# A change to a kernel

A Trainium2 kernel in raw Bass. Each change is traced through the code before it is run; then its result is given, and at the end why.

## The inputs

The reference program's inputs, by name, type and shape:

~~~text
x: float32 [4, 512, 512]
ctx_1024: float32 [4, 512, 256]
L0_xattn_in_proj_w: float32 [512, 256]
L0_xattn_conv_w: float32 [512, 1, 4]
L0_xattn_conv_b: float32 [512]
L0_xattn_x_proj_w: float32 [48, 512]
L0_xattn_dt_proj_w: float32 [512, 16]
L0_xattn_dt_proj_b: float32 [512]
L0_xattn_A_log: float32 [512, 16]
L0_xattn_D: float32 [512]
L0_ffn_gate_w: float32 [16, 512]
L0_ffn_sgate_w: float32 [1, 512]
L0_ffn_w13: float32 [16, 704, 512]
L0_ffn_w2: float32 [16, 512, 352]
L0_ffn_shared_gate_up_w: float32 [2816, 512]
L0_ffn_shared_down_w: float32 [512, 1408]
L1_xattn_in_proj_w: float32 [512, 256]
L1_xattn_conv_w: float32 [512, 4]
L1_xattn_conv_b: float32 [512]
L1_xattn_x_proj_w: float32 [48, 512]
L1_xattn_dt_proj_w: float32 [512, 16]
L1_xattn_dt_proj_b: float32 [512]
L1_xattn_A_log: float32 [512, 16]
L1_xattn_D: float32 [512]
L1_ffn_w_gate: float32 [2048, 512]
L1_ffn_w_up: float32 [2048, 512]
L1_ffn_w_down: float32 [512, 2048]
~~~

## The kernel

This version passes the check below. Parts that the changes do not touch are left out, as marked.

~~~python
import concourse.bass as bass
from concourse import mybir
from contextlib import ExitStack
F32 = mybir.dt.float32
F16 = mybir.dt.float16
BF16 = mybir.dt.bfloat16
I32 = mybir.dt.int32
U32 = mybir.dt.uint32
ALU = mybir.AluOpType
ACT = mybir.ActivationFunctionType
AX = mybir.AxisListType
ds = bass.ds
P = 128
B, L, H = 4, 512, 512
T = B * L
TT = T // P
DM = 256
DI, NS, DC, DR = 512, 16, 4, 16
KC = DI // P
HC = KC // 2
HK = H // P
E, TOPK, IE = 16, 4, 352
# ... lines 23 to 33 left out
R = 4
# ... lines 35 to 38 left out
STEPS = 2 * NS
# ... lines 40 to 42 left out
class Mem:
    def __init__(self, nc, ctx, tag):
        self.nc, self.ctx, self.tag, self.sems = nc, ctx, tag, []
    def sb(self, name, shape, dt=F32):
        return self.ctx.enter_context(self.nc.sbuf_tensor(f"{self.tag}_{name}", shape, dt))
    def ps(self, name, shape, dt=F32):
        return self.ctx.enter_context(self.nc.psum_tensor(f"{self.tag}_{name}", shape, dt))
    def sem(self, name):
        self.sems.append(self.ctx.enter_context(self.nc.semaphore(f"{self.tag}_{name}")))
        return self.sems[-1]
    def clear(self):
        with self.nc.Block() as block:
            @block.sync
            def _(sp):
# ... lines 57 to 65 stand in the diff
        self.w_x = m.sb("w_x", [P, KC, 96 + DR])
        self.w_up = m.sb("w_up", [P, DI])
        self.cw = m.sb("cw", [P, KC, DC])
        self.cb = m.sb("cb", [P, KC])
        self.db = m.sb("db", [P, KC])
        self.alog = m.sb("alog", [P, KC, NS])
        self.A = m.sb("A", [P, KC, NS])
        self.Dv = m.sb("Dv", [P, KC])
        self.ident = m.sb("ident", [P, P])
        self.U = m.sb("U", [P, dbl, KC, L])
        self.dlt = m.sb("dlt", [P, dbl, KC, L])
# ... lines 77 to 83 stand in the diff
        if alone:
            self.diagD = m.sb("diagD", [P, KC, P])
            self.pair = m.sb("pair", [P, 2, HC, L])
        if not alone:
            self.acc = self.hs[:, 0:2, :, :].rearrange("p a b t -> p (a b) t")
            self.tmp = self.hs[:, 2:4, :, :].rearrange("p a b t -> p (a b) t")
# ... lines 90 to 99 stand in the diff
        self.a_neg = m.sem("a_neg")
        self.diag_rdy = m.sem("diag_rdy")
        self.in_rdy = m.sem("in_rdy")
# ... lines 103 to 109 left out
        self.ar_rdy = m.sem("ar_rdy")
        self.e_rdy = m.sem("e_rdy")
        self.t_rdy = m.sem("t_rdy")
# ... lines 113 to 120 stand in the diff
        self.prod_done = m.sem("prod_done")
        self.acc_done = m.sem("acc_done")
        self.pair_done = m.sem("pair_done")
        self.sum_done = m.sem("sum_done")
        self.y_init = m.sem("y_init")
        self.y_out = m.sem("y_out")
        self.y_dram = m.sem("y_dram")
    def load(self, sp):
        d, l = self.d, self.l
        for dst, src in [(self.ident[:], d["ident"]), (self.sel[:], d["sel"]),
# ... lines 131 to 137 left out
    def load_ctx(self, sp, b):
        if b:
            sp.wait_ge(self.in_rdy, KC * b)
        sp.dma_start(self.cx[:], self.d["ctxT"].rearrange("(k p) n -> p k n", p=P)[:, :, b * L:(b + 1) * L])\
          .then_inc(self.cx_in, 16)
    def store_y(self, sp, y_ssm, b):
        if self.alone:
            sp.wait_ge(self.y_out, 2 * b + 2)
        else:
            sp.wait_ge(self.acc_done, (b + 1) * STEPS + R)
        sp.dma_start(y_ssm[b * L:(b + 1) * L, :].rearrange("(k p) n -> p k n", p=P),
                     self.U[:, b % self.dbl, :, :]).then_inc(self.y_dram, 16)
    def pe_start(self, pe):
        if self.alone:
            pe.sem_inc(self.sum_done, 1)
        pe.wait_ge(self.loaded, 160)
    def pe_in(self, pe, b, c):
        nc, g = self.nc, b * KC + c
        pe.wait_ge(self.cx_in, 16 * (b + 1))
        if c >= 2:
            pe.wait_ge(self.conv_v, 3 * (g - 1))
# ... lines 159 to 165 stand in the diff
        mm.then_inc(self.in_rdy, 1)
    def pe_x(self, pe, b):
        pe.wait_ge(self.u_rdy, b + 1)
        for c in range(KC):
            mm = self.nc.tensor.matmul(self.pw[0][0:96 + DR, :], self.w_x[:, c, :], self.U[:, b % self.dbl, c, :],
                                       start=(c == 0), stop=(c == KC - 1))
        mm.then_inc(self.xp_rdy, 1)
    def pe_dt(self, pe, b, c):
        pe.wait_ge(self.dts_rdy, b + 1)
        if c == 1:
            pe.wait_ge(self.bc_split, 5 * (b + 1))
        if c >= 2:
# ... lines 178 to 202 stand in the diff
        nc = self.nc
        act.wait_ge(self.loaded, 160)
# ... lines 205 to 211 stand in the diff
        act.wait_ge(self.in_rdy, b * KC + c + 1)
        if b:
            act.wait_ge(self.d_step, 3 * b)
            if not self.alone:
                act.wait_ge(self.acc_done, b * STEPS + R)
        self.nc.scalar.activation(self.acc[:, c, :], self.pw[c % 2][:], ACT.Identity,
                                  bias=self.cb[:, c:c + 1], scale=self.cw[:, c, DC - 1:DC]).then_inc(self.conv_a, 1)
    def act_u(self, act, b):
        act.wait_ge(self.conv_v, 3 * KC * (b + 1))
        if b >= self.dbl:
            act.wait_ge(self.y_dram, 16 * (b - self.dbl + 1))
        self.nc.scalar.activation(self.U[:, b % self.dbl, :, :], self.acc, ACT.Silu).then_inc(self.u_rdy, 1)
    def act_dt(self, act, b):
        act.wait_ge(self.xp_rdy, b + 1)
        self.nc.scalar.copy(self.low[96:96 + DR, :], self.pw[0][96:96 + DR, :]).then_inc(self.dts_rdy, 1)
    def act_z(self, act, b, c):
# ... lines 228 to 230 left out
        nc.scalar.activation(self.acc[:, c, :], self.pw[(c + 1) % 2][:], ACT.Abs, bias=self.db[:, c:c + 1])
        nc.scalar.activation(self.dlt[:, b % self.dbl, c, :], self.pw[(c + 1) % 2][:], ACT.Relu,
                             bias=self.db[:, c:c + 1]).then_inc(self.ar_rdy, 1)
    def act_e(self, act, b):
        act.wait_ge(self.ar_rdy, (b + 1) * KC)
        self.nc.scalar.activation(self.acc, self.acc, ACT.Exp, scale=-1.0).then_inc(self.e_rdy, 1)
# ... lines 237 to 249 stand in the diff
            ex = nc.scalar.activation(self.dA[:, q, k, 1:L], self.dlt[:, b % self.dbl, c, 1:L], ACT.Exp,
                                      scale=self.A[:, c, ds(n, 1)])
        ex.then_inc(self.exp_rdy, 1)
# ... lines 253 to 259 stand in the diff
        dve.wait_ge(self.loaded, 160)
        for c in range(KC if self.alone else 0):
# ... lines 262 to 268 stand in the diff
        dve.wait_ge(self.conv_a, g + 1)
        for t in range(1, DC):
            if t > 1:
                dve.wait_ge(self.conv_v, 3 * g + t - 1)
            self.nc.vector.scalar_tensor_tensor(
                out=acc[:, c, t:L], in0=self.pw[c % 2][:, 0:L - t], scalar=cw[:, c, DC - 1 - t:DC - t],
                in1=acc[:, c, t:L], op0=ALU.mult, op1=ALU.add).then_inc(self.conv_v, 1)
    def dve_split(self, dve, b):
        V, q, part, rest, ps = self.nc.vector, 5 * b, self.bc3[:, b % self.dbl, :], self.low[64:96, :], self.pw[0]
        dve.wait_ge(self.xp_rdy, b + 1)
        V.tensor_copy(part, ps[0:96, :]).then_inc(self.bc_split, 1)
        dve.wait_ge(self.bc_split, q + 1)
        V.tensor_tensor(rest, ps[64:96, :], part[64:96, :], ALU.subtract).then_inc(self.bc_split, 1)
        V.tensor_tensor(part[32:64, :], ps[32:64, :], part[32:64, :], ALU.subtract).then_inc(self.bc_split, 1)
# ... lines 283 to 292 left out
    def dve_delta(self, dve, b):
        V, D_ = self.nc.vector, self.dlt[:, b % self.dbl, :, :]
        dve.wait_ge(self.q_rdy, b + 1)
        V.tensor_tensor(D_, D_, self.acc, ALU.add).then_inc(self.d_step, 1)
        dve.wait_ge(self.d_step, 3 * b + 1)
        dve.wait_ge(self.ln_rdy, b + 1)
        V.tensor_tensor(D_, D_, self.tmp, ALU.add).then_inc(self.d_step, 1)
        dve.wait_ge(self.d_step, 3 * b + 2)
        V.tensor_tensor(self.du[:, b % self.dbl, :, :], D_, self.U[:, b % self.dbl, :, :], ALU.mult)\
# ... lines 302 to 318 stand in the diff
        if self.alone:
            pool.sem_inc(self.pair_done, 2)
        else:
            pool.sem_inc(self.acc_done, R)
    def pool_pair(self, pool, p, j):
        pool.wait_ge(self.prod_done, 2 * p + 2 + R)
        if not isinstance(p, int) or p:
            pool.wait_ge(self.sum_done, p)
        self.nc.gpsimd.tensor_tensor(self.pair[:, j // 2, :, :], self.hs[:, j, :, :], self.hs[:, j + 1, :, :],
                                     ALU.add).then_inc(self.pair_done, 1)
    def pool_y_init(self, pool, b):
        U = self.U[:, b % self.dbl, :, :]
        pool.wait_ge(self.d_step, 3 * (b + 1))
        self.nc.gpsimd.tensor_tensor(U, U, self.Dv[:].unsqueeze(2).to_broadcast([P, KC, L]), ALU.mult)\
            .then_inc(self.y_init, 1)
        pool.wait_ge(self.y_init, b + 1)
    def pool_add(self, pool, b, half, s, j):
        Y = self.U[:, b % self.dbl, half * HC:(half + 1) * HC, :]
        pool.wait_ge(self.prod_done, s + 1 + R)
        pool.wait_ge(self.acc_done, s + R)
# ... lines 339 to 352 stand in the diff
        whi = m.sb("whi", [P, 2, CW], F16)
        wlo = m.sb("wlo", [P, 2, CW], F16)
# ... lines 355 to 360 left out
        with nc.Block() as block:
            @block.sync
            def _(sp):
                S.load(sp)
                S.load_ctx(sp, 0)
                def w_load(k, i):
                    sp.dma_start(wst[:, k, :], d["w_all"][:, ds(i * (2 * CW) + k * CW, CW)]).then_inc(w_in[k], 16)
                def w_store(k, i, n):
                    sp.wait_ge(lo_rdy, n)
                    sp.dma_start(d["w_hi"][:, ds(i * (2 * CW) + k * CW, CW)], whi[:, k, :]).then_inc(w_out[k], 16)
                    sp.dma_start(d["w_lo"][:, ds(i * (2 * CW) + k * CW, CW)], wlo[:, k, :]).then_inc(w_out[k], 16)
# ... lines 372 to 383 left out
                sp.wait_ge(S.y_dram, 16 * B)
            @block.tensor
            def _(pe):
                S.pe_start(pe)
                def prologue(b, at):
                    if at == 0 or at == 3:
                        for c in range(2):
                            S.pe_in(pe, b, c + (2 if at else 0))
                    if at == 7:
                        S.pe_x(pe, b)
                    if at == 9 or at == 11:
                        for c in range(2):
                            S.pe_dt(pe, b, c + (2 if at == 11 else 0))
# ... lines 397 to 422 stand in the diff
                for b in range(B):
# ... lines 424 to 430 stand in the diff
                def prologue(b, at):
                    for c in range(2):
                        if at == 1 or at == 4:
                            S.act_conv(act, b, c + (2 if at == 4 else 0))
                        if at == 4 and c == 1 and b + 1 < B:
                            S.load_ctx(act, b + 1)
                        if at == 10 or at == 12:
                            S.act_z(act, b, c + (2 if at == 12 else 0))
                    if at == 6:
                        S.act_u(act, b)
                    if at == 8:
                        S.act_dt(act, b)
                    if at == 12:
                        S.act_e(act, b)
                    if at == 14:
                        S.act_ln(act, b)
                def hi(k, i):
                    act.wait_ge(w_in[k], 16 * i + 16)
                    if not isinstance(i, int) or i:
                        act.wait_ge(w_out[k], 32 * i)
                    nc.scalar.activation(whi[:, k, :], wst[:, k, :], ACT.Copy, scale=WS).then_inc(hi_rdy, 1)
                def scan(b, half):
# ... lines 453 to 459 stand in the diff
                                S.store_y(act, y_ssm, b - 1)
                        if n % 2 == 0:
                            hi(n // 2, s0 // R)
                        if b + 1 < B:
# ... lines 464 to 470 stand in the diff
                                prologue(b + 1, n + R)
# ... lines 472 to 478 stand in the diff
                    prologue(0, at)
                for b in range(B):
                    scan(b, 0)
                    scan(b, 1)
                S.act_y(act, B - 1, 1)
                S.store_y(act, y_ssm, B - 1)
            @block.vector
            def _(dve):
                S.dve_start(dve)
                def prologue(b, at):
                    if at == 2 or at == 5:
                        for c in range(2):
                            S.dve_conv(dve, b, c + (2 if at == 5 else 0))
                    if at == 8:
                        S.dve_split(dve, b)
                    if at == 13:
                        S.dve_t(dve, b)
                    if at == 15:
                        S.dve_delta(dve, b)
                def lo(k, i):
                    dve.wait_ge(hi_rdy, 2 * i + (k + 1))
                    if not isinstance(i, int) or i:
                        dve.wait_ge(w_out[k], 32 * i)
                    nc.vector.scalar_tensor_tensor(out=wlo[:, k, :], in0=wst[:, k, :], scalar=WS, in1=whi[:, k, :],
                                                   op0=ALU.mult, op1=ALU.subtract).then_inc(lo_rdy, 1)
                def scan(b, half):
                    s0, p0 = b * STEPS + half * NS, (b * STEPS + half * NS) // 2
                    dve.wait_ge(S.d_step, 3 * (b + 1))
                    for n in range(R):
                        S.dve_step(dve, b, half, s0 + n, p0 + n // 2, n)
                        if n % 2:
                            lo(n // 2, s0 // R)
                        if b + 1 < B:
                            prologue(b + 1, n + R * half)
                    if half:
                        for n in range(R, NS):
                            S.dve_step(dve, b, half, s0 + n, p0 + n // 2, n % R)
                            if n % 2:
                                lo(n % R // 2, (s0 + n) // R)
                            if b + 1 < B:
                                prologue(b + 1, n + R)
# ... lines 520 to 543 left out
def gate(nc, l, d, X, y_ssm, r):
    with ExitStack() as ctx:
        m = Mem(nc, ctx, f"gate{l}")
        ident = m.sb("ident", [P, P])
# ... lines 548 to 562 left out
        y_in = [m.sem(f"y_in{i}") for i in range(B)]
# ... lines 564 to 579 left out
        with nc.Block() as block:
            @block.sync
            def _(sp):
                sp.dma_start(ident[:], d["ident"]).then_inc(loaded, 16)
# ... lines 584 to 592 left out
            def _(dve):
# ... lines 594 to 602 left out
                nc.vector.scalar_tensor_tensor(out=nmr[:, 0, :], in0=mv[:, :, 0], scalar=-1.0, in1=rstd[:, 0, :],
                                               op0=ALU.mult, op1=ALU.mult).then_inc(ln_rdy, 1)
# ... lines 605 to 618 left out
                def layernorm(b):
# ... lines 620 to 623 left out
                    nc.vector.scalar_tensor_tensor(out=nmr[:, 1, own], in0=r["mv"][:, own, 0], scalar=-1.0,
                                                   in1=rstd[:, 1, own], op0=ALU.mult, op1=ALU.mult).then_inc(ln_rdy, 1)
                    dve.wait_ge(ln_rdy, b + 2)
                    for c in range(KC):
# ... lines 628 to 631 left out
                        nc.vector.tensor_scalar(xn[:, i % 4, :], X[:, i, :], rstd[:, 1, i:i + 1], nmr[:, 1, i:i + 1],
                                                ALU.mult, ALU.add).then_inc(xn_rdy, 1)
# ... lines 634 to 641 left out
            def _(act):
# ... lines 643 to 656 left out
                def evac(b):
                    for c in range(KC):
# ... lines 659 to 662 left out
                        nc.scalar.copy(xT[:, i % 4, :, :], pn[i % 2][:]).then_inc(xT_rdy, 1)
                if l == 0:
# ... lines 665 to 671 left out
                    nc.scalar.copy(r["logit"][:], plog[:, :, 0:E + 1]).then_inc(lg_out, 1)
            @block.gpsimd
            def _(pool):
                for i in range(TT):
                    pool.wait_ge(y_in[i // KC], 16)
                    pool.wait_ge(g_rdy, i + 1)
                    nc.gpsimd.tensor_tensor(Y[:, i, :], Y[:, i, :], G[:, i, :], ALU.mult).then_inc(yg_rdy, 1)
            @block.tensor
            def _(pe):
# ... lines 681 to 690 left out
                def router(b):
# ... lines 692 to 699 left out
                    for t in range(KC):
                        i = b * KC + t
                        pe.wait_ge(xT_rdy, i + 1)
                        for k in range(HK):
                            mm = nc.tensor.matmul(plog[:, i, 0:E + 1], xT[:, i % 4, k, :], wr[:, k, :],
                                                  start=(k == 0), stop=(k == HK - 1))
                        mm.then_inc(lg_rdy, 1)
# ... lines 707 to 714 left out
def routing(nc, d, r):
    with ExitStack() as ctx:
# ... lines 717 to 762 left out
        with nc.Block() as block:
# ... lines 764 to 776 left out
            def _(dve):
# ... lines 778 to 786 left out
                V.tensor_tensor(ex[:], logit, mx[:].unsqueeze(2).to_broadcast([P, TT, E]), ALU.subtract).then_inc(mx_rdy, 1)
# ... lines 788 to 820 left out
                for k in range(TOPK):
                    q = V.tensor_tensor(oh[:, k, :, :], oh[:, k, :, :], base[:], ALU.mult)
# ... lines 823 to 832 left out
                for g in range(TT * TOPK):
# ... lines 834 to 837 left out
                    V.tensor_scalar(ohs[:, g % 4, :], col[:, 0:NSTEP], stf[:, i, k:k + 1], tok[:, i:i + 1],
                                    ALU.is_equal, ALU.mult).then_inc(oh_rdy, 1)
                own(V.tensor_tensor(scm[:], start[0:1, :].unsqueeze(1).to_broadcast([1, NSTEP, E]),
                                    col[0:1, 0:NSTEP].unsqueeze(2).to_broadcast([1, NSTEP, E]), ALU.is_le))
# ... lines 842 to 844 left out
                own(V.tensor_tensor(scm[:], scm[:], turn[:].unsqueeze(1).to_broadcast([1, NSTEP, E]), ALU.mult))
# ... lines 846 to 861 left out
                    nc.tensor.matmul(pi[:], ohp[:, g % 4, :], ohs[:, g % 4, :], start=(g == 0),
                                     stop=(g == G - 1)).then_inc(oh_used, 1)
# ... lines 864 to 870 stand in the diff
        xg = m.sb("xg", [P, 2, H])
        ist = m.sb("ist", [P, 2], U32)
# ... lines 873 to 880 left out
        px = m.ps("px", [P, HK, P])
        ph = m.ps("ph", [P, 3, P])
        pg = m.ps("pg", [P, IE])
        pu = m.ps("pu", [P, IE])
        py = m.ps("py", [P, H])
# ... lines 886 to 905 left out
        PRO = 4
        PER = PRO + STEPS
        assert B * PER == NALL
        def halves(eng, one, b, h):
            g0, s0 = b * PER + PRO + h * NS, b * STEPS + h * NS
            change = g0 + R - 2 < NA <= g0 + NS - 3
# ... lines 912 to 919 left out
        with nc.Block() as block:
            @block.sync
            def _(sp):
                S.load(sp)
                S.load_ctx(sp, 0)
                for n in range(NEX):
                    e = E + n if n < NSH else n - NSH
                    if n >= WR:
                        f = sp.value_load(r["first"][0:1, n - WR + 1:n - WR + 2], min_val=1, max_val=NALL)
                        sp.wait_ge(y_rdy, f)
                        sp.sem_inc(w_free, 1)
# ... lines 931 to 935 left out
                    sp.sem_inc(w_rdy, 1)
                sp.wait_ge(S.y_dram, 16 * B)
            @block.gpsimd
            def _(pool):
                S.pool_start(pool)
                def fetch(g, j):
                    nc.gpsimd.tensor_copy(ist[:, j:j + 1], r["idx"][:, ds(g, 1)]).then_inc(ix_rdy, 1)
                    pool.wait_ge(ix_rdy, g + 1)
                    pool.sem_inc(ix_seen, 1)
# ... lines 945 to 952 left out
                for b in range(B):
                    def one(half, g, g2, s, p, n, j, routed):
# ... lines 955 to 958 left out
                        if not (isinstance(n, int) and s == b * STEPS):
                            last = 0 if isinstance(n, int) and n == 0 else half
# ... lines 961 to 972 left out
            def _(pe):
# ... lines 974 to 984 left out
                def down(g):
# ... lines 986 to 989 left out
                    for q, (_, n) in enumerate(ICH):
                        for z, (ht, W) in enumerate(((hth, Wh), (hth, Wl), (htl, Wh))):
                            mm = nc.tensor.matmul(py[:], ht[0:n, q, :], w_of(W, w, n, o + q * H, H),
                                                  start=(q == 0 and z == 0), stop=(q == 2 and z == 2))
                    mm.then_inc(y_rdy, 1)
# ... lines 995 to 1001 left out
                def up(g):
                    w = slot_of(g)
                    n = pe.value_load(r["tab"][0:1, 0, ds(g, 1)], min_val=1, max_val=NEX)
                    pe.wait_ge(xl_rdy, g + 1)
                    pe.wait_ge(w_rdy, n)
                    for k in range(HK):
                        for xt, W, z in ((xth, Wh, 0), (xth, Wl, 1), (xtl, Wh, 2)):
                            for ps, o in ((pg, 0), (pu, IE)):
                                mm = nc.tensor.matmul(ps[:], xt[:, k, :], w_of(W, w, P, k * 2 * IE + o, IE),
                                                      start=(k == 0 and z == 0), stop=(k == HK - 1 and z == 2))
                    mm.then_inc(gu_rdy, 1)
                def down_before(g):
                    if not isinstance(g, int) or g >= 2:
                        down(g - 2)
                def second(g):
                    if not isinstance(g, int) or g >= 1:
# ... lines 1018 to 1020 left out
                for b in range(B):
# ... lines 1022 to 1038 left out
                            S.pe_dt(pe, b, 2)
                            S.pe_dt(pe, b, 3)
                    def one(h, g, g2, s, p, n, j, routed):
# ... lines 1042 to 1050 stand in the diff
                h_transpose(NALL - 1)
                down(NALL - 1)
            @block.scalar
            def _(act):
# ... lines 1055 to 1057 left out
                def h_hi(g):
                    act.wait_ge(th_rdy, g + 1)
                    nc.scalar.copy(hth[:, 0:2, :], ph[:, 0:2, :])
                    nc.scalar.copy(hth[0:96, 2, :], ph[0:96, 2, :]).then_inc(hth_rdy, 1)
# ... lines 1062 to 1064 left out
                def y_store(g, j):
                    act.wait_ge(py_read, g + 1)
                    act.dma_start(r["y_d"][ds(g * P - NA * P, P), :], yo[:, j, :]).then_inc(y_st[j], 16)
                def late(g, j, routed):
                    if not isinstance(g, int) or g >= 1:
# ... lines 1070 to 1074 left out
                for b in range(B):
                    for at in range(PRO):
# ... lines 1077 to 1083 left out
                        if at == 1:
                            S.act_conv(act, b, 2)
                            S.act_conv(act, b, 3)
                            if b + 1 < B:
# ... lines 1088 to 1099 left out
                            S.act_e(act, b)
                            S.act_ln(act, b)
                    def one(h, g, g2, s, p, n, j, routed):
# ... lines 1103 to 1110 stand in the diff
                for j in range(2):
                    y_store(NALL - 2 + j, j)
                S.store_y(act, y_ssm, B - 1)
# ... lines 1114 to 1116 left out
            def _(dve):
                def x_lo(g):
                    dve.wait_ge(xh_rdy, g + 1)
                    nc.vector.scalar_tensor_tensor(out=xtl[:], in0=px[:], scalar=XS, in1=xth[:],
                                                   op0=ALU.mult, op1=ALU.subtract).then_inc(xl_rdy, 1)
# ... lines 1122 to 1126 left out
                def silu_up(g):
                    dve.wait_ge(sg_rdy, g + 1)
                    nc.vector.scalar_tensor_tensor(out=sg[:], in0=sg[:], scalar=1.0, in1=pg[:],
                                                   op0=ALU.add, op1=ALU.mult).then_inc(gt_rdy, 1)
                    dve.wait_ge(gt_rdy, g + 1)
                    nc.vector.scalar_tensor_tensor(out=hh[:], in0=pu[:], scalar=0.5 * HS / (XS * WS) ** 2, in1=sg[:],
                                                   op0=ALU.mult, op1=ALU.mult).then_inc(hh_rdy, 1)
                def y(g, g2, j, routed):
                    if not routed:
                        t = dve.value_load(r["tab"][0:1, 2, ds(g, 1)], min_val=0, max_val=TT - 1)
                    dve.wait_ge(y_rdy, g + 1)
                    if routed:
                        if not isinstance(g, int) or g >= NA + 2:
                            dve.wait_ge(y_st[j], 16 * g2 - 16 * (NA // 2))
                        nc.vector.tensor_scalar(yo[:, j, :], py[:], 1.0 / (HS * WS), None, ALU.mult).then_inc(py_read, 1)
                        return
                    if not isinstance(g, int) or g:
                        dve.wait_ge(py_read, g)
                    xs = X[:, ds(t, 1), :].rearrange("p o n -> p (o n)")
                    nc.vector.scalar_tensor_tensor(out=xs, in0=py[:], scalar=sigs[:, ds(t, 1)], in1=xs,
                                                   op0=ALU.mult, op1=ALU.add).then_inc(py_read, 1)
                def y_before(g, g2, j, routed):
                    if not isinstance(g, int) or g >= 2:
                        y(g - 2, g2 - 1, j, routed)
                nc.vector.tensor_scalar(sigs[:], r["sig"][:], 1.0 / (HS * WS), None, ALU.mult).then_inc(sg_scl, 1)
                S.dve_start(dve)
                dve.wait_ge(sg_scl, 1)
                for b in range(B):
                    for at in range(PRO):
# ... lines 1156 to 1168 left out
                            S.dve_split(dve, b)
                        if at == 3:
                            S.dve_t(dve, b)
                            S.dve_delta(dve, b)
                    def one(half, g, g2, s, p, n, j, routed):
                        x_lo(g)
                        S.dve_step(dve, b, half, s, p, j)
                        y_before(g, g2, j % 2, routed)
                        h_lo(g - 1)
                        silu_up(g)
                    halves(dve, one, b, 0)
                    halves(dve, one, b, 1)
# ... lines 1181 to 1186 left out
def combine(nc, d, r, X, Wq, wsc):
    with ExitStack() as ctx:
# ... lines 1189 to 1192 left out
        W = m.sb("W", [P, NP, IF])
# ... lines 1194 to 1198 left out
        pa = m.ps("pa", [P, 4])
# ... lines 1200 to 1213 left out
        with nc.Block() as block:
# ... lines 1215 to 1249 left out
            def _(dve):
# ... lines 1251 to 1260 left out
                def scales():
                    dve.wait_ge(all_rdy, 1)
                    V.tensor_scalar(wsc[:], pa[:, 0:3], 1.0 / (H * IF), EPS, ALU.mult, ALU.add).then_inc(sc_rdy, 1)
# ... lines 1264 to 1268 left out
                for g in range(TT * TOPK):
# ... lines 1270 to 1273 left out
                    V.scalar_tensor_tensor(out=X[:, i, :], in0=yr[:, g % NR, :], scalar=r["w8"][:, i, k:k + 1],
                                           in1=X[:, i, :], op0=ALU.mult, op1=ALU.add).then_inc(used, 1)
# ... lines 1276 to 1284 left out
def quant_ffn(nc, d, r, X, Wq, wsc, out):
    with ExitStack() as ctx:
        m = Mem(nc, ctx, "ffn")
        ident = m.sb("ident", [P, P], BF16)
# ... lines 1289 to 1331 left out
        with nc.Block() as block:
            @block.sync
            def _(sp):
                sp.dma_start(ident[:], d["ident_bf"]).then_inc(loaded, 16)
# ... lines 1336 to 1340 left out
            def _(dve):
# ... lines 1342 to 1351 left out
                V.scalar_tensor_tensor(out=nmr[:], in0=mv[:, :, 0], scalar=-1.0, in1=rstd[:], op0=ALU.mult,
                                       op1=ALU.mult).then_inc(ln_rdy, 1)
# ... lines 1354 to 1361 left out
                def add(i):
                    dve.wait_ge(dn_rdy, i + 1)
                    V.scalar_tensor_tensor(out=X[:, i, :], in0=pd[:], scalar=sh[:, i, 3:4], in1=X[:, i, :],
                                           op0=ALU.mult, op1=ALU.add).then_inc(x_rdy, 1)
                x_scale(0)
                x_scale(1)
                for i in range(TT):
                    dve.wait_ge(xs_rdy, i + 1)
                    for f in range(FC):
                        g, own_f = i * FC + f, gg[:, i % 2, f * 512:(f + 1) * 512]
                        dve.wait_ge(sg_rdy, g + 1)
                        V.scalar_tensor_tensor(out=own_f, in0=pu[g % 2][:], scalar=sx[:, i, 4:5], in1=own_f,
                                               op0=ALU.mult, op1=ALU.mult).then_inc(gh_rdy, 1)
# ... lines 1375 to 1396 left out
            def _(act):
# ... lines 1398 to 1410 left out
                def x_evac(i):
                    act.wait_ge(tx_rdy, i + 1)
                    nc.scalar.copy(xqT[:, i % 2, :, :], pt[0][:, 0:HK, :]).then_inc(xqT_rdy, 1)
                def h_evac(i, a):
                    act.wait_ge(th_rdy, 2 * i + a + 1)
                    nc.scalar.copy(hqT[:, i % 2, 8 * a:8 * a + 8, :], pt[a][:]).then_inc(hqT_rdy, 1)
# ... lines 1417 to 1452 left out
            def _(pe):
# ... lines 1454 to 1471 left out
                def down(i):
                    if i:
                        pe.wait_ge(x_rdy, i)
                    for k in range(FK):
                        if k % 8 == 0:
                            pe.wait_ge(hqT_rdy, 2 * i + k // 8 + 1)
                        mm = nc.tensor.matmul(pd[:], hqT[:, i % 2, k, :], Wq[2][:, k // 4, (k % 4) * H:(k % 4 + 1) * H],
                                              start=(k == 0), stop=(k == FK - 1))
                    mm.then_inc(dn_rdy, 1)
                x_transpose(0)
                for i in range(TT):
                    pe.wait_ge(xqT_rdy, i + 1)
                    for f in range(FC):
# ... lines 1485 to 1487 left out
                        for ps, w in ((pg, 0), (pu, 1)):
                            for k in range(HK):
                                mm = nc.tensor.matmul(ps[g % 2][:], xqT[:, i % 2, k, :], Wq[w][:, k, f * 512:(f + 1) * 512],
                                                      start=(k == 0), stop=(k == HK - 1))
                        mm.then_inc(gu_rdy, 1)
# ... lines 1493 to 1596 left out
~~~

## The check

Each version is built for the chip and then run in the instruction-level simulator with its race detector on. The run must end, and the outputs must be finite and agree with the reference within bounds. A version can fail by a data race, a semaphore race, a deadlock, NaN or inf, wrong values, a read of memory that it has not written, or a refusal by the build. The simulator fills memory that was never written with NaN and refuses most reads of bytes that still belong to an earlier tile.

## Change 1, to the kernel above

~~~diff
--- before.py
+++ after.py
@@ -57,9 +57,9 @@
                 for s in self.sems:
                     sp.sem_clear(s)
 class Ssm:
-    def __init__(self, nc, m, l, d, dbl, nb, ny, ring, alone):
-        self.alone, self.ny = alone, ny
-        self.nc, self.l, self.d, self.dbl, self.nb, self.ring = nc, l, d, dbl, nb, ring
+    def __init__(self, nc, m, l, d, dbl, ring, alone):
+        self.alone = alone
+        self.nc, self.l, self.d, self.dbl, self.ring = nc, l, d, dbl, ring
         self.sel = m.sb("sel", [96, 2 * NS, P], BF16)
         self.cx = m.sb("cx", [P, 2, L])
         self.w_in = m.sb("w_in", [P, 2, DI])
@@ -77,7 +77,6 @@
         self.du = m.sb("du", [P, dbl, KC, L])
         self.bc3 = m.sb("bc3", [96, dbl, L], BF16)
         self.low = m.sb("low", [P, L])
-        self.Bs = m.sb("Bs", [P, ring, L])
         self.Cs = m.sb("Cs", [P, R, L])
         self.dA = m.sb("dA", [P, ring, HC, L])
         self.hs = m.sb("hs", [P, R, HC, L])
@@ -90,10 +89,11 @@
         else:
             self.acc = m.sb("acc", [P, KC, L])[:]
             self.tmp = m.sb("tmp", [P, KC, L])[:]
-        self.pB = [m.ps(f"pB{i}", [P, L]) for i in range(nb)]
-        self.pC = [m.ps(f"pC{i}", [P, L]) for i in range(nb)]
-        self.pY = [[m.ps(f"pY{i}{k}", [P, L]) for k in range(HC)] for i in range(ny)]
-        self.pw = [m.ps(f"pw{i}", [P, L]) for i in range(2)] if alone else [self.pB[0], self.pC[0]]
+        self.bu = m.ps("bu", [P, HC, L])
+        self.pB = m.ps("pB", [P, L])
+        self.pC = m.ps("pC", [P, L]) if alone else self.pB
+        self.pY = [m.ps(f"pY{k}", [P, L]) for k in range(HC)] if alone else None
+        self.pw = [m.ps(f"pw{i}", [P, L]) for i in range(2)] if alone else [self.bu[:, k, :] for k in range(2)]
         self.loaded = m.sem("loaded")
         self.cx_in = m.sem("cx_in")
         self.a_exp = m.sem("a_exp")
@@ -113,8 +113,9 @@
         self.q_rdy = m.sem("q_rdy")
         self.ln_rdy = m.sem("ln_rdy")
         self.d_step = m.sem("d_step")
-        self.bc_rdy = m.sem("bc_rdy")
-        self.bc_evac = m.sem("bc_evac")
+        self.b_rdy = m.sem("b_rdy")
+        self.c_rdy = m.sem("c_rdy")
+        self.c_evac = m.sem("c_evac")
         self.exp_rdy = m.sem("exp_rdy")
         self.bu_done = m.sem("bu_done")
         self.scan_done = m.sem("scan_done")
@@ -159,7 +160,7 @@
         elif b:
             pe.wait_ge(self.ar_rdy, b * KC)
             if not self.alone:
-                pe.wait_ge(self.bc_evac, b * STEPS + self.nb)
+                pe.wait_ge(self.scan_done, b * STEPS + self.ring)
         for k in range(2):
             mm = nc.tensor.matmul(self.pw[c % 2][:], self.w_in[:, k, c * P:(c + 1) * P], self.cx[:, k, :],
                                   start=(k == 0), stop=(k == 1))
@@ -178,25 +179,31 @@
             pe.wait_ge(self.ar_rdy, b * KC + c - 1)
         self.nc.tensor.matmul(self.pw[(c + 1) % 2][:], self.w_up[96:96 + DR, c * P:(c + 1) * P],
                               self.low[96:96 + DR, :], start=True, stop=True).then_inc(self.dtz_rdy, 1)
-    def pe_spread(self, pe, b, s, n, j):
-        nc = self.nc
-        pe.wait_ge(self.bc_evac, s + 1)
-        nc.tensor.matmul(self.pB[j % self.nb][:], self.sel[:, ds(n, 1), :], self.bc3[:, b % self.dbl, :],
-                         start=True, stop=True)
-        nc.tensor.matmul(self.pC[j % self.nb][:], self.sel[:, ds(n + NS, 1), :], self.bc3[:, b % self.dbl, :],
-                         start=True, stop=True).then_inc(self.bc_rdy, 1)
+    def pe_spread_b(self, pe, b, s, n):
+        pe.wait_ge(self.bu_done, s + 1)
+        if not self.alone:
+            pe.wait_ge(self.c_evac, s + 1)
+        self.nc.tensor.matmul(self.pB[:], self.sel[:, ds(n, 1), :], self.bc3[:, b % self.dbl, :],
+                              start=True, stop=True).then_inc(self.b_rdy, 1)
+    def pe_spread_c(self, pe, b, s, n):
+        if self.alone:
+            pe.wait_ge(self.c_evac, s + 1)
+        else:
+            pe.wait_ge(self.bu_done, s + 2)
+        self.nc.tensor.matmul(self.pC[:], self.sel[:, ds(n + NS, 1), :], self.bc3[:, b % self.dbl, :],
+                              start=True, stop=True).then_inc(self.c_rdy, 1)
     def pe_y_init(self, pe, b, half):
-        if 2 * b + half - self.ny >= 0:
-            pe.wait_ge(self.y_out, 2 * b + half + 1 - self.ny)
+        if 2 * b + half > 0:
+            pe.wait_ge(self.y_out, 2 * b + half)
         for k in range(HC):
-            mm = self.nc.tensor.matmul(self.pY[half % self.ny][k][:], self.diagD[:, half * HC + k, :],
+            mm = self.nc.tensor.matmul(self.pY[k][:], self.diagD[:, half * HC + k, :],
                                        self.U[:, b % self.dbl, half * HC + k, :],
                                        start=True, stop=False, skip_group_check=True)
         mm.then_inc(self.y_init, 1)
-    def pe_sum(self, pe, half, p, par, last=False):
+    def pe_sum(self, pe, p, par, last=False):
         pe.wait_ge(self.pair_done, p + 3)
         for k in range(HC):
-            mm = self.nc.tensor.matmul(self.pY[half % self.ny][k][:], self.ident[:], self.pair[:, par, k, :],
+            mm = self.nc.tensor.matmul(self.pY[k][:], self.ident[:], self.pair[:, par, k, :],
                                        start=False, stop=last, skip_group_check=True)
         mm.then_inc(self.sum_done, 1)
     def act_start(self, act):
@@ -205,7 +212,7 @@
         nc.scalar.activation(self.alog[:], self.alog[:], ACT.Exp).then_inc(self.a_exp, 1)
         act.wait_ge(self.a_exp, 1)
         nc.scalar.activation(self.A[:], self.alog[:], ACT.Copy, scale=-1.0).then_inc(self.a_neg, 1)
-        act.sem_inc(self.bc_evac, self.nb)
+        act.sem_inc(self.c_evac, 1)
         act.wait_ge(self.a_neg, 1)
         act.wait_ge(self.diag_rdy, KC + 1 if self.alone else 1)
     def act_conv(self, act, b, c):
@@ -237,13 +244,12 @@
     def act_ln(self, act, b):
         act.wait_ge(self.q_rdy, b + 1)
         self.nc.scalar.activation(self.tmp, self.tmp, ACT.Ln, bias=1.0).then_inc(self.ln_rdy, 1)
-    def act_step(self, act, b, half, s, n, j):
+    def act_c(self, act, s, j):
+        act.wait_ge(self.c_rdy, s + 1)
+        act.wait_ge(self.prod_done, s + 1)
+        self.nc.scalar.copy(self.Cs[:, j, :], self.pC[:]).then_inc(self.c_evac, 1)
+    def act_exp(self, act, b, half, s, n, j):
         nc, q = self.nc, j % self.ring
-        act.wait_ge(self.bc_rdy, s + 1)
-        act.wait_ge(self.bu_done, s + 1)
-        nc.scalar.copy(self.Bs[:, q, :], self.pB[j % self.nb][:])
-        act.wait_ge(self.prod_done, s + 1)
-        nc.scalar.copy(self.Cs[:, j, :], self.pC[j % self.nb][:]).then_inc(self.bc_evac, 1)
         act.wait_ge(self.scan_done, s + 1)
         for k in range(HC):
             c = half * HC + k
@@ -253,7 +259,7 @@
     def act_y(self, act, b, half):
         act.wait_ge(self.sum_done, (2 * b + half + 1) * NS // 2 + 1)
         for k in range(HC):
-            cp = self.nc.scalar.copy(self.U[:, b % self.dbl, half * HC + k, :], self.pY[half % self.ny][k][:])
+            cp = self.nc.scalar.copy(self.U[:, b % self.dbl, half * HC + k, :], self.pY[k][:])
         cp.then_inc(self.y_out, 1)
     def dve_start(self, dve):
         nc = self.nc
@@ -262,7 +268,7 @@
             nc.vector.tensor_scalar(self.diagD[:, c, :], self.ident[:], self.Dv[:, c:c + 1], None,
                                     ALU.mult).then_inc(self.diag_rdy, 1)
         nc.vector.memset(self.dA[:, :, :, 0:1], 0.0).then_inc(self.diag_rdy, 1)
-        dve.sem_inc(self.bu_done, self.ring)
+        dve.sem_inc(self.bu_done, 1)
         dve.sem_inc(self.scan_done, self.ring)
     def dve_conv(self, dve, b, c):
         g, acc, cw = b * KC + c, self.acc, self.cw
@@ -302,17 +308,19 @@
          .then_inc(self.d_step, 1)
     def dve_step(self, dve, b, half, s, p, j):
         nc, q = self.nc, j % self.ring
-        dve.wait_ge(self.bc_evac, s + 1 + self.nb)
+        dve.wait_ge(self.b_rdy, s + 1)
+        dve.wait_ge(self.scan_done, s + self.ring)
+        nc.vector.tensor_tensor(self.bu[:], self.du[:, b % self.dbl, half * HC:(half + 1) * HC, :],
+                                self.pB[:].unsqueeze(1).to_broadcast([P, HC, L]), ALU.mult).then_inc(self.bu_done, 1)
         if self.alone:
             dve.wait_ge(self.pair_done, p + 1)
         else:
             dve.wait_ge(self.acc_done, s + 1)
-        nc.vector.tensor_tensor(self.hs[:, j, :, :], self.du[:, b % self.dbl, half * HC:(half + 1) * HC, :],
-                                self.Bs[:, q:q + 1, :].to_broadcast([P, HC, L]), ALU.mult).then_inc(self.bu_done, 1)
         dve.wait_ge(self.exp_rdy, s + 1)
-        dve.wait_ge(self.bu_done, s + 1 + self.ring)
-        flat = self.hs[:, j, :, :].rearrange("p k t -> p (k t)")
-        nc.vector.tensor_tensor_scan(flat, self.dA[:, q, :, :].rearrange("p k t -> p (k t)"), flat,
+        dve.wait_ge(self.bu_done, s + 2)
+        nc.vector.tensor_tensor_scan(self.hs[:, j, :, :].rearrange("p k t -> p (k t)"),
+                                     self.dA[:, q, :, :].rearrange("p k t -> p (k t)"),
+                                     self.bu[:].rearrange("p k t -> p (k t)"),
                                      0.0, ALU.mult, ALU.add).then_inc(self.scan_done, 1)
     def pool_start(self, pool):
         pool.sem_inc(self.prod_done, R)
@@ -339,14 +347,14 @@
         self.nc.gpsimd.tensor_tensor(Y, Y, self.hs[:, j, :, :], ALU.add).then_inc(self.acc_done, 1)
     def pool_step(self, pool, s, j):
         pool.wait_ge(self.scan_done, s + 1 + self.ring)
-        pool.wait_ge(self.bc_evac, s + 1 + self.nb)
+        pool.wait_ge(self.c_evac, s + 2)
         self.nc.gpsimd.tensor_tensor(self.hs[:, j, :, :], self.hs[:, j, :, :],
                                      self.Cs[:, j:j + 1, :].to_broadcast([P, HC, L]), ALU.mult)\
             .then_inc(self.prod_done, 1)
 def ssm_first(nc, d, X, y_ssm):
     with ExitStack() as ctx:
         m = Mem(nc, ctx, "ssm0")
-        S = Ssm(nc, m, 0, d, dbl=2, nb=1, ny=2, ring=R, alone=True)
+        S = Ssm(nc, m, 0, d, dbl=2, ring=R, alone=True)
         NCH = 2 * B * STEPS // R
         CW = NEX * WE // NCH
         wst = m.sb("wst", [P, 2, CW])
@@ -397,26 +405,31 @@
                 def scan(b, half):
                     s0, p0 = b * STEPS + half * NS, (b * STEPS + half * NS) // 2
                     pe.wait_ge(S.bc_split, 5 * (b + 1))
+                    for n in range(R):
+                        S.pe_spread_b(pe, b, s0 + n, n)
+                        S.pe_spread_c(pe, b, s0 + n, n)
+                        if (b or half) and n % 2:
+                            S.pe_sum(pe, p0 + n // 2 - 2, n // 2, last=(n == 3))
+                        if n < R - 1 and b + 1 < B:
+                            prologue(b + 1, n + R * half)
                     S.pe_y_init(pe, b, half)
-                    for n in range(R):
-                        S.pe_spread(pe, b, s0 + n, n, n)
-                        if (b or half) and n % 2:
-                            S.pe_sum(pe, 1 - half, p0 + n // 2 - 2, n // 2, last=(n == 3))
-                        if b + 1 < B:
-                            prologue(b + 1, n + R * half)
+                    if b + 1 < B:
+                        prologue(b + 1, R - 1 + R * half)
                     if half:
                         for n in range(R, NS):
-                            S.pe_spread(pe, b, s0 + n, n, n % R)
+                            S.pe_spread_b(pe, b, s0 + n, n)
+                            S.pe_spread_c(pe, b, s0 + n, n)
                             if n % 2:
-                                S.pe_sum(pe, half, p0 + n // 2 - 2, n // 2 % 2)
+                                S.pe_sum(pe, p0 + n // 2 - 2, n // 2 % 2)
                             if b + 1 < B:
                                 prologue(b + 1, n + R)
                         return
                     with pe.Fori(1, NS // R) as i:
                         for j in range(R):
-                            S.pe_spread(pe, b, R * i + (s0 + j), R * i + j, j)
+                            S.pe_spread_b(pe, b, R * i + (s0 + j), R * i + j)
+                            S.pe_spread_c(pe, b, R * i + (s0 + j), R * i + j)
                             if j % 2:
-                                S.pe_sum(pe, half, (R // 2) * i + (p0 + j // 2 - 2), j // 2)
+                                S.pe_sum(pe, (R // 2) * i + (p0 + j // 2 - 2), j // 2)
                 for at in range(AT):
                     prologue(0, at)
                 pe.wait_ge(S.diag_rdy, KC + 1)
@@ -424,7 +437,7 @@
                     scan(b, 0)
                     scan(b, 1)
                 for p in range(2):
-                    S.pe_sum(pe, 1, B * STEPS // 2 - 2 + p, p, last=(p == 1))
+                    S.pe_sum(pe, B * STEPS // 2 - 2 + p, p, last=(p == 1))
             @block.scalar
             def _(act):
                 S.act_start(act)
@@ -453,7 +466,8 @@
                     s0 = b * STEPS + half * NS
                     act.wait_ge(S.d_step, 3 * (b + 1))
                     for n in range(R):
-                        S.act_step(act, b, half, s0 + n, n, n)
+                        S.act_c(act, s0 + n, n)
+                        S.act_exp(act, b, half, s0 + n, n, n)
                         if n == R - 1 and (b or half):
                             S.act_y(act, b - 1 + half, 1 - half)
                             if not half:
@@ -464,7 +478,8 @@
                             prologue(b + 1, n + R * half)
                     if half:
                         for n in range(R, NS):
-                            S.act_step(act, b, half, s0 + n, n, n % R)
+                            S.act_c(act, s0 + n, n % R)
+                            S.act_exp(act, b, half, s0 + n, n, n % R)
                             if n % 2 == 0:
                                 hi(n % R // 2, (s0 + n) // R)
                             if b + 1 < B:
@@ -472,7 +487,8 @@
                         return
                     with act.Fori(1, NS // R) as i:
                         for j in range(R):
-                            S.act_step(act, b, half, R * i + (s0 + j), R * i + j, j)
+                            S.act_c(act, R * i + (s0 + j), j)
+                            S.act_exp(act, b, half, R * i + (s0 + j), R * i + j, j)
                             if j % 2 == 0:
                                 hi(j // 2, i + s0 // R)
                 for at in range(AT):
@@ -864,7 +880,7 @@
 def experts_and_ssm(nc, d, r, X, y_ssm):
     with ExitStack() as ctx:
         m = Mem(nc, ctx, "moe")
-        S = Ssm(nc, m, 1, d, dbl=1, nb=1, ny=0, ring=2, alone=False)
+        S = Ssm(nc, m, 1, d, dbl=1, ring=2, alone=False)
         ident = S.ident
         Wh = m.sb("Wh", [P, WR, WE], F16)
         Wl = m.sb("Wl", [P, WR, WE], F16)
@@ -1042,9 +1058,10 @@
                         x_transpose(g, g2, j % 2)
                         if isinstance(n, int) and s == b * STEPS:
                             pe.wait_ge(S.ar_rdy, (b + 1) * KC)
-                        S.pe_spread(pe, b, s, n, j)
+                        S.pe_spread_b(pe, b, s, n)
                         down_before(g)
                         second(g)
+                        S.pe_spread_c(pe, b, s, n)
                     for h in range(2):
                         halves(pe, one, b, h)
                 down(NALL - 2)
@@ -1103,8 +1120,9 @@
                         x_hi(g)
                         if isinstance(n, int) and s == b * STEPS:
                             act.wait_ge(S.d_step, 3 * (b + 1))
-                        S.act_step(act, b, h, s, n, j)
+                        S.act_exp(act, b, h, s, n, j)
                         late(g, j % 2, routed)
+                        S.act_c(act, s, j)
                     halves(act, one, b, 0)
                     halves(act, one, b, 1)
                 h_hi(NALL - 1)
~~~

### Trace

1. The diff by hunk.
 - `Ssm.__init__`: `nb`, `ny` and SBUF `Bs` go. New PSUM `bu` [P,2,512]; single `pB`; `pC` is its own tensor if alone, else `pB`; one pair `pY`; in the expert phase `pw` is the two halves of `bu`.
 - Semaphores: `bc_rdy`/`bc_evac` become `b_rdy`, `c_rdy`, `c_evac`.
 - `pe_in` waits on `scan_done`.
 - `pe_spread` splits in two. `pe_y_init`, `pe_sum` and `act_y` use one `pY`.
 - Initial counts: `c_evac` 1, `bu_done` 1.
 - `act_step` becomes `act_c` and `act_exp`. `dve_step` writes `bu` in PSUM and the scan reads it. `pool_step` waits on `c_evac`.
 - `ssm_first`: y_init moves behind the first four steps. Expert phase: PE issues C after `second(g)`, ACT copies C after `late`.

2. PSUM space. Alone: bu 4096 B = 2 banks, pB 1, pC 1, pY 2, pw 2, so 8 of 8. Expert phase: bu 2, pB 1, and px, ph, pg, pu, py at most one each (2048, 1536, 1408, 1408, 2048 B), so 8. Both fit exactly. Every matmul still targets one 2 KiB bank: `self.bu[:, k, :]` is 512 fp32, on a bank boundary. SBUF shrinks.

3. Operand rules. The product has `du` (SBUF) and `pB` (PSUM) as inputs and fp32 `bu` as output. The scan has `dA` (SBUF) and `bu` (PSUM), output `hs`. Each has one PSUM tensor input, within the limit of one that the Trainium skill gives on its PSUM page. Is a VectorE access across two banks legal? The SBUF page reports VectorE fp32 PSUM reads and writes stepping one 2 KiB row into the next bank, as intended. The flattened `bu` is contiguous, 1024 elements. Column 0 of each `dA` block stays zero from the memset, so k=1 starts fresh.

4. `bu` hazards. `dve.wait_ge(self.scan_done, s + self.ring)`: the initial value is ring, so this means scans 0..s-1 finished; s=0 passes at once. The scan waits `bu_done, s + 2` = 1+(s+1), its own product. Both directions on the same engine are fenced.

5. `pB` and `pC` alone. B(s) waits `bu_done, s + 1`: product s-1 has read pB. s=0: 1 by the initial increment. C(s) waits `c_evac, s + 1`: copy s-1 is done. ACT reads pC and DVE reads pB in different banks. No overlap with a PE write.

6. The shared bank in the expert phase. B(s) waits product s-1 and copy s-1. C(s) waits `bu_done, s + 2`, so product s has read B. At s=5: B needs bu_done 6 and c_evac 6, C needs bu_done 7. `act_c` waits `c_rdy, s + 1`. PE, DVE, PE, ACT strictly alternate.

7. `Cs`. `act_c` waits `prod_done, s + 1` with initial 4: product s-4 is done, the last user of slot j. Pool waits `c_evac, s + 2`, which is copy s. Exact.

8. `hs` is now first written by the scan. The wait on `pair_done, p + 1` (initial 2) gives pair p-2, the previous owner of slot j; `acc_done, s + 1` (initial 4) gives add s-4. Both still precede the scan. `dA`: `act_exp` waits `scan_done, s + 1`, i.e. scan s-ring. Good for ring 4 and 2.

9. `pw` on `bu` in the expert phase. Could `pe_in` for b=1 overwrite `bu` while scan 31 reads it? It waits `scan_done` 32+2 = 34, which is all 32 scans. Conversely product 32 follows `b_rdy` 33, and PE issues that B only after `S.ar_rdy, (b + 1) * KC`, so ACT has read every dt result. DVE's split reads are earlier on DVE's FIFO queue and waited on through `bc_split`. Act and DVE reads of pw[0] after `pe_x` are in partitions 96.. and 0..95, different quadrants.

10. `bc3`. With dbl=1 the next `dve_split` waits `xp_rdy`, raised by a matmul after the batch's last C spread. Matmuls complete in program order, so the reads are over.

11. `pY` alone. Half (0,1): sums for p=6 at n=1 and p=7 at n=3 go into the old contents, then `pe_y_init` waits `y_out` 1, set by `act_y(0,0)`. The first new sum is p0, at n=5 or at Fori i=1, j=1 (2·1+p0-2). It follows y_init. The final sums p=62, 63 close the last half. Each bank holds one group. y_init reads U[b] for its own half, which `act_y` rewrites only after that half's sums.

12. Does the y_init move deadlock? `act_y` sits at ACT n=3, behind C(s0+3), whose spread PE has issued, and behind exp(s0+3), needing scan s0-1. ACT prologue steps before it are at=1 in half 0, needing PE at=0, and at=4 and 6 in half 1, needing PE at=3, at the end of half 0. at=6 needs DVE at=5, at its n=1. PE at=7 comes after y_init; its first users are ACT and DVE at=8, at n=4. No cycle.

13. Later alone steps now couple PE to DVE: B(n+1) needs product n. DVE's product n comes before its prologue piece at n+4, so split (at 8), t (13) and delta (15) never stand before the product PE needs for the input they await. ACT at 12 (n=8) needs PE at 11 (n=7), closed.

14. Expert-phase cycle. PE order: B(s), down(g-2), second(g), C(s). DVE: x_lo(g), step(s), y(g-2), h_lo(g-1), silu(g). ACT: x_hi(g), exp(s), late, C copy(s). DVE step s needs B(s), exp(s) and add s-4, all before C(s). `late` needs work from `second(g)` or DVE, none behind C(s). Pool's product s waits longer for C, but it already waited on scan s, itself behind x_lo(g); so the gather of g already preceded it. x_transpose(g+1) comes after C(s), which needs nothing from product s. The middle lines of Pool and `late` are left out.

15. Semaphore discipline. Each new semaphore is raised by one engine only, in order (compute completions, for `c_evac` behind a sequencer increment), so no wait has two possible sources. All go through `m.sem`, hence the common clear.

16. Weighing. No printed line leaves a gap. The riskiest new access is the prologue matmul into `bu` after the previous scans, closed by `pe.wait_ge(self.scan_done, b * STEPS + self.ring)` and, the other way, by `ar_rdy` before the first B. Remaining risk is a build rule on the two-bank PSUM operand, or unseen lines. The forecast is a pass.

Verdict before the run: it passes the check (chance of passing: 84 in 100).

### Result

The version failed with a data race.

~~~text
RaceCondition: Single-core race (core 0)
READ(moe_du) without proper synchronization with prior op WRITE(moe_du) which is DVE instruction #789, but this READ is only synchronized with DVE instructions through #788.
Prior Instruction I-24782 : DVE TensorTensor wait:S[moe_d_step]>=2 out=[dt.float32@moe_du_set:[[2048, 128], [1, 2048]]] in=[dt.float32@moe_dlt_set:[[2048, 128], [1, 2048]], dt.float32@moe_U_set:[[2048, 128], [1, 2048]]] op=AluOpType.mult  update:S[moe_d_step]++1
Current Instruction I-24787 : DVE TensorTensor wait:S[moe_scan_done]>=2 out=[dt.float32@moe_bu_set:[[1024, 128], [1, 1024]]] in=[dt.float32@moe_du_set:[[2048, 128], [1, 1024]], dt.float32@moe_pB_set:[[512, 128], [0, 2], [1, 512]]] op=AluOpType.mult  update:S[moe_bu_done]++1
~~~

## Trying a fix

DVE #789 is the last multiplication of `dve_delta` in batch 0 (it waits `d_step` >= 2): it writes `du` and raises `d_step` to 3. The current instruction is the first product of `dve_step`, s = 0. Its `scan_done` >= 2 is met by the initial ring of 2, and `b_rdy` >= 1 counts only B(0), which does not wait for `du`. Queue order alone does not fence the read. The removed `dve.wait_ge(self.bc_evac, s + 1 + self.nb)` did: count 2 needed ACT's copy 0, issued after `act.wait_ge(S.d_step, 3 * (b + 1))`. Putting `b_rdy` there lost that path. A repair must order the product after `d_step` 3(b+1). `ssm_first` already waits so in DVE's `scan`; only the expert phase lacks it, and once per batch behind `dve_delta` is enough.

~~~diff
--- before.py
+++ after.py
@@ -1189,4 +1189,5 @@
                             S.dve_t(dve, b)
                             S.dve_delta(dve, b)
+                            dve.wait_ge(S.d_step, 3 * (b + 1))
                     def one(half, g, g2, s, p, n, j, routed):
                         x_lo(g)
~~~

`d_step` rises three times per batch, so 3(b+1) counts the `du` write itself, and every product of the batch follows the wait on DVE. The wait looks only at an increment of an instruction already issued before it on that engine, so it adds no cycle; the next increments belong to the next batch. No space changes. What remains is another ordering that `bc_evac` carried in the expert phase, likely only in left-out lines; `hs`, `dA`, `Cs` and `bu` keep their own waits. A pass is expected. Chance of passing: 88 in 100.

The patched version passed the check.

The pass confirms the cause: `dve.wait_ge(S.d_step, 3 * (b + 1))` orders every product of the batch behind the write of `du`, a cure that keeps the whole change. The batch's first `x_lo(g)`, which does not read `du`, now waits too. The forecast's "likely only in left-out lines" was a guess. The patched version was not run on a chip.

## Why change 1 failed

A read needs a wait or an explicit drain that covers the completion of the write, directly or through another engine's count, even on one engine: the message demands proper synchronization, and the Trainium skill's VectorE page agrees that queue order does not make a same-engine read-after-write safe. Whether a chip is harmed is unclear: that page reports that one intervening DVE op removed the stale read, and `x_lo(g)` stands between.

The trace in hindsight. No step visited the ordering of `du`. Step 3 names it only as a legal SBUF operand, and step 4 closes with "Both directions on the same engine are fenced", which holds for `bu` alone. The removed `dve.wait_ge(self.bc_evac, s + 1 + self.nb)` was never turned into a list of what it also carried.

The printed code was enough: in the expert phase DVE goes from `x_lo(g)` straight into `S.dve_step`, while the DVE scan of `ssm_first` opens with its own `d_step` wait. Asking who writes `du`, and which count the product awaits at s=0, gives the race.

Step 14 walked this very DVE order but asked only about cycles, not data. Step 16's "No printed line leaves a gap" is therefore false. Step 12 misplaces PE's piece at=3: it follows the first four steps of half 0 and comes before the `Fori` loop, not at the end of the half; its finding of no cycle stands. The counts recomputed in steps 8, 9 and 11 hold.

To carry over. When a wait on another engine's semaphore is removed or replaced, list every read and write it ordered indirectly, including the waiting engine's own earlier ones, for each caller; here one caller had a direct `d_step` wait and the other did not.
